# Moving the x, h1 and Wz transposes from the tensor engine to DMA spreads plus 32×32 vector transposes in a two-layer recurrence

A Trainium2 kernel in raw Bass, reviewed for correctness before it was run.

## The reference

~~~python
import numpy as np
import jax
import jax.numpy as jnp
def _softmax(x, axis=-1):
    return jax.nn.softmax(x, axis=axis)
def _gelu(x):
    return jax.nn.gelu(x, approximate=True)
def _silu(x):
    return jax.nn.silu(x)
def _sigmoid(x):
    return jax.nn.sigmoid(x)
def _layernorm(x, axis=-1, eps=1e-05):
    m = jnp.mean(x, axis=axis, keepdims=True)
    v = jnp.var(x, axis=axis, keepdims=True)
    return (x - m) / jnp.sqrt(v + eps)
def _scatter_add(tgt, idx, src, axis=0):
    return tgt.at[idx].add(src)
def _segment_sum(src, seg, n):
    return jax.ops.segment_sum(src, seg, n)
kernel_name = 'mk_cond_resid_d2_seqx_r2_6e4bb0'
def setup_inputs(seed: int=0):
    np.random.seed(seed)
    _w = jnp.asarray
    def _rec_inputs():
        import jax
        import jax.numpy as jnp
        _rk = jax.random.key(seed)
        x = -1.528e-05 + 0.9999 * jax.random.normal(jax.random.fold_in(_rk, 1), (128, 128, 512), jnp.float32)
        _lenS = 128 - jax.random.randint(jax.random.fold_in(_rk, 7), (128,), 0, max(1, 128 // 4) + 1, jnp.int32)
        _lenS2 = 128 - jax.random.randint(jax.random.fold_in(_rk, 8), (128,), 0, max(1, 128 // 4) + 1, jnp.int32)
        cond_1024 = -0.00608245 + 1.00131 * jax.random.normal(jax.random.fold_in(_rk, 11), (128, 512), jnp.float32)
        return (x, cond_1024)
    x, cond_1024 = _rec_inputs()
    def _L0_cond_setup():
        import jax, jax.numpy as jnp
        import numpy as np
        LATENT = 512
        key = jax.random.key(seed)
        k1, k2, k3, k4 = jax.random.split(key, 4)
        B, T, D = (64, 256, LATENT)
        h_t = jax.random.normal(k1, (B, D), dtype=jnp.float32)
        z = jax.random.normal(k2, (B, T, D), dtype=jnp.float32)
        bound = 1.0 / np.sqrt(2 * D)
        W = jax.random.uniform(k3, (D, 2 * D), minval=-bound, maxval=bound, dtype=jnp.float32)
        b = jax.random.uniform(k4, (D,), minval=-bound, maxval=bound, dtype=jnp.float32)
        alpha = jnp.full((D,), 0.1, dtype=jnp.float32)
        return {'h_t': h_t, 'z': z, 'W': W, 'b': b, 'alpha': alpha}
    _L0_cond_all = _L0_cond_setup()
    _L0_cond_in = {k: v for k, v in _L0_cond_all.items() if k in ('W', 'b', 'alpha')}
    del _L0_cond_all
    def _L1_cond_setup():
        import jax, jax.numpy as jnp
        import numpy as np
        N, T, D, H = (64, 256, 512, 512)
        key = jax.random.key(seed)
        k1, k2, k3, k4 = jax.random.split(key, 4)
        x = jax.random.normal(k1, (N, T, D), dtype=jnp.float32)
        h0 = jax.random.normal(k2, (N, H), dtype=jnp.float32)
        Wx = jax.random.normal(k3, (D, H), dtype=jnp.float32) / jnp.sqrt(jnp.float32(D))
        Wh = jax.random.normal(k4, (H, H), dtype=jnp.float32) / jnp.sqrt(jnp.float32(H))
        b = jnp.zeros((H,), dtype=jnp.float32)
        return {'x': x, 'h0': h0, 'Wx': Wx, 'Wh': Wh, 'b': b}
    _L1_cond_all = _L1_cond_setup()
    _L1_cond_in = {k: v for k, v in _L1_cond_all.items() if k in ('Wx', 'Wh', 'b')}
    del _L1_cond_all
    return {'x': x, 'cond_1024': cond_1024, 'L0_cond_W': _L0_cond_in['W'], 'L0_cond_b': _L0_cond_in['b'], 'L0_cond_alpha': _L0_cond_in['alpha'], 'L1_cond_Wx': _L1_cond_in['Wx'], 'L1_cond_Wh': _L1_cond_in['Wh'], 'L1_cond_b': _L1_cond_in['b']}
def reference(x, cond_1024, L0_cond_W, L0_cond_b, L0_cond_alpha, L1_cond_Wx, L1_cond_Wh, L1_cond_b):
    import jax
    import jax.numpy as jnp
    def _L0_cond_ref(h_t, z, W, b, alpha):
        import jax, jax.numpy as jnp
        import numpy as np
        LATENT = 512
        D = h_t.shape[-1]
        Wh = W[:, :D]
        Wz = W[:, D:]
        leak = 1.0 - alpha
        def step(h, z_t):
            gate = jax.nn.sigmoid(h @ Wh.T + z_t @ Wz.T + b)
            h_new = jnp.tanh(h * leak + gate * z_t)
            return (h_new, h_new)
        _, hs = jax.lax.scan(step, h_t, jnp.swapaxes(z, 0, 1))
        return jnp.swapaxes(hs, 0, 1)
    def _L1_cond_ref(x, h0, Wx, Wh, b):
        import jax, jax.numpy as jnp
        import numpy as np
        N, T, D, H = (64, 256, 512, 512)
        xw = jnp.einsum('ntd,dh->nth', x, Wx) + b
        def step(prev_h, xw_t):
            next_h = jnp.tanh(xw_t + prev_h @ Wh)
            return (next_h, next_h)
        _, hs = jax.lax.scan(step, h0, jnp.swapaxes(xw, 0, 1))
        return jnp.swapaxes(hs, 0, 1)
    x = x + _L0_cond_ref(cond_1024, x, L0_cond_W, L0_cond_b, L0_cond_alpha)
    x = x + _L1_cond_ref(x, cond_1024, L1_cond_Wx, L1_cond_Wh, L1_cond_b)
    return x
_drawn_inputs = setup_inputs
def setup_inputs(seed=0):
    import zlib
    import numpy as np
    out = dict(_drawn_inputs(seed))
    spreads = {'L0_cond_alpha': (0.10000000149011612, 0.6), 'L1_cond_b': (0.0, 0.1)}
    factors = {'L0_cond_b': 26.719}
    for name, (base, spread) in spreads.items():
        noise = np.random.default_rng([zlib.crc32(name.encode()), seed]).standard_normal(out[name].shape)
        drawn = base * np.exp(spread * noise) if base else spread * noise
        out[name] = jnp.asarray(drawn.astype(out[name].dtype))
    for name, factor in factors.items():
        out[name] = (out[name] * factor).astype(out[name].dtype)
    return out
~~~

## The kernel before

This version passed the check below.

~~~python
from contextlib import ExitStack
import concourse.bass as bass
from concourse import mybir
F32 = mybir.dt.float32
F32R = mybir.dt.float32r
ALU = mybir.AluOpType
ACT = mybir.ActivationFunctionType
P = 128
CH = 2
RING = 2 * CH
DMA_INC = 16
def cond_recurrences(nc: bass.Bass, x, cond, W0, b0, alpha, Wx, Wh1, b1, out):
    B, T, D = x.shape
    K = D // P
    LOOPS = (T - 2) // RING
    CHUNKS = T // CH
    assert B == P and D % P == 0 and D <= 512 and T % RING == 0
    with ExitStack() as ctx:
        def sb(name, shape, dt=F32):
            return ctx.enter_context(nc.sbuf_tensor(name, shape, dt))
        def bank(name):
            return ctx.enter_context(nc.psum_tensor(name, [P, D], F32))
        def sem(name):
            return ctx.enter_context(nc.semaphore(name))
        ident = sb("ident", [P, P])
        bias0 = sb("bias0", [P, D])
        bias1 = sb("bias1", [P, D])
        leak = sb("leak", [P, D])
        w0_rows = [sb(f"w0_rows_{n}", [P, K, D]) for n in ("wz", "wh0")]
        w1_raw = [sb(f"w1_raw_{n}", [P, K, D]) for n in ("wx", "wh1")]
        wz, wh0, wx, wh1 = [[sb(f"{n}_{part}", [P, K, D], F32R) for part in ("hi", "lo")]
                            for n in ("wz", "wh0", "wx", "wh1")]
        xs = sb("xs", [P, RING, D])
        outs = sb("outs", [P, RING, D])
        h_init = sb("h_init", [P, D])
        pre0 = sb("pre0", [P, D])
        gate = sb("gate", [P, D])
        gated = sb("gated", [P, D])
        leaked = sb("leaked", [P, D])
        arg0 = sb("arg0", [P, D])
        h0 = sb("h0", [P, 2, D])
        x1 = sb("x1", [P, 2, D])
        pre1 = sb("pre1", [P, D])
        h1 = sb("h1", [P, 2, D])
        xT = sb("xT", [P, 2, D])
        x1T = sb("x1T", [P, D])
        xT_hi, xT_lo = sb("xT_hi", [P, D], F32R), sb("xT_lo", [P, D], F32R)
        x1T_hi, x1T_lo = sb("x1T_hi", [P, D], F32R), sb("x1T_lo", [P, D], F32R)
        h0T_hi, h0T_lo = sb("h0T_hi", [P, D], F32R), sb("h0T_lo", [P, D], F32R)
        h1T_hi, h1T_lo = sb("h1T_hi", [P, D], F32R), sb("h1T_lo", [P, D], F32R)
        acc0 = [bank(f"acc0_{i}") for i in range(2)]
        acc1 = [bank(f"acc1_{i}") for i in range(2)]
        turn_x, turn_h0, turn_h1 = bank("turn_x"), bank("turn_h0"), bank("turn_h1")
        turn_w = [bank("turn_w"), *acc1]
        ident_zeroed, ident_ready = sem("ident_zeroed"), sem("ident_ready")
        vec_loaded = sem("vec_loaded")
        leak_ready = sem("leak_ready")
        cond_loaded = sem("cond_loaded")
        w_loaded = {n: sem(f"{n}_loaded") for n in ("wz", "wh0", "wx", "wh1")}
        w0_turned, w0_hi_made, w0_lo_made = sem("w0_turned"), sem("w0_hi_made"), sem("w0_lo_made")
        w1_hi_made, w1_lo_made = sem("w1_hi_made"), sem("w1_lo_made")
        x_loaded = [sem(f"x_loaded_{i}") for i in range(2)]
        stored = [sem(f"stored_{i}") for i in range(2)]
        x_turned, xT_copied = sem("x_turned"), sem("xT_copied")
        xT_hi_made, xT_lo_made = sem("xT_hi_made"), sem("xT_lo_made")
        acc0_done, pre0_made = sem("acc0_done"), sem("pre0_made")
        gate_made, gated_made, leaked_made = sem("gate_made"), sem("gated_made"), sem("leaked_made")
        arg0_made, h0_made = sem("arg0_made"), sem("h0_made")
        h0_turned, h0T_hi_made, h0T_lo_made = sem("h0_turned"), sem("h0T_hi_made"), sem("h0T_lo_made")
        x1T_made, x1T_hi_made, x1T_lo_made = sem("x1T_made"), sem("x1T_hi_made"), sem("x1T_lo_made")
        x1_made = sem("x1_made")
        acc1_done, pre1_made, h1_made = sem("acc1_done"), sem("pre1_made"), sem("h1_made")
        h1_turned, h1T_hi_made, h1T_lo_made = sem("h1_turned"), sem("h1T_hi_made"), sem("h1T_lo_made")
        out_made = sem("out_made")
        def slots(eng, slot, last):
            for s in range(RING + 1):
                slot(0, s)
            with eng.Fori(1, LOOPS) as q:
                for j in range(1, RING + 1):
                    slot(q, j)
            for s in range(LOOPS * RING + 1, last + 1):
                slot(0, s)
        def from_on(first, q, j):
            return not isinstance(q, int) or j >= first
        def before(end, q, j):
            return not isinstance(q, int) or j < end
        block = ctx.enter_context(nc.Block())
        @block.sync
        def _(sp):
            def load_x(c, parity):
                sp.dma_start(xs[:, parity * CH:(parity + 1) * CH, :],
                             x[:, bass.ds(c * CH, CH), :]).then_inc(x_loaded[parity], DMA_INC)
            def store(c, parity):
                sp.dma_start(out[:, bass.ds(c * CH, CH), :],
                             outs[:, parity * CH:(parity + 1) * CH, :]).then_inc(stored[parity], DMA_INC)
            load_x(0, 0)
            sp.dma_start(h_init[:, :], cond).then_inc(cond_loaded, DMA_INC)
            for n, half in (("wz", 1), ("wh0", 0)):
                sp.dma_start(w0_rows[1 - half][:, :, :], W0[:, half * D:(half + 1) * D].rearrange(
                    "(j p) d -> p j d", p=P)).then_inc(w_loaded[n], DMA_INC)
            for dst, src in ((leak, alpha), (bias0, b0), (bias1, b1)):
                sp.dma_start(dst[:, :], src.partition_broadcast(P)).then_inc(vec_loaded, DMA_INC)
            load_x(1, 1)
            for n, dst, src in (("wx", w1_raw[0], Wx), ("wh1", w1_raw[1], Wh1)):
                sp.dma_start(dst[:, :, :], src.rearrange("(k p) n -> p k n", p=P)).then_inc(w_loaded[n], DMA_INC)
            def chunk(q, parity, more):
                c = q * 2 + parity
                if more:
                    sp.wait_ge(x1_made, c * CH + CH)
                    load_x(c + 2, parity)
                sp.wait_ge(out_made, c * CH + CH)
                store(c, parity)
            with sp.Fori(0, CHUNKS // 2 - 1) as q:
                for parity in range(2):
                    chunk(q, parity, True)
            for parity in range(2):
                chunk(CHUNKS // 2 - 1, parity, False)
            for parity in range(2):
                sp.wait_ge(stored[parity], DMA_INC * (CHUNKS // 2))
        @block.tensor
        def _(pe):
            def turn(dst, src):
                for k in range(K):
                    mm = nc.tensor.transpose(dst[:, k * P:(k + 1) * P], src[:, k * P:(k + 1) * P], ident[:, :])
                return mm
            def product(acc, left_hi, left_lo, w, opens, closes, lo_made, lo_count):
                for k in range(K):
                    for n, part in enumerate(w):
                        nc.tensor.matmul(acc[:, :], left_hi[:, k * P:(k + 1) * P], part[:, k, :],
                                         start=opens and k == 0 and n == 0, stop=False)
                pe.wait_ge(lo_made, lo_count)
                for k in range(K):
                    mm = nc.tensor.matmul(acc[:, :], left_lo[:, k * P:(k + 1) * P], w[0][:, k, :],
                                          start=False, stop=closes and k == K - 1)
                return mm
            def turn_step_x(q, j):
                if j % CH == 0:
                    pe.wait_ge(x_loaded[j // CH % 2], (q + j // RING + 1) * DMA_INC)
                if from_on(1, q, j):
                    pe.wait_ge(xT_copied, q * RING + j)
                turn(turn_x, xs[:, j % RING, :]).then_inc(x_turned, 1)
            def input0(q, j):
                pe.wait_ge(xT_hi_made, q * RING + j + 1)
                if from_on(2, q, j):
                    pe.wait_ge(pre0_made, q * RING + j - 1)
                product(acc0[j % 2], xT_hi, xT_lo, wz, True, False, xT_lo_made, q * RING + j + 1)
            def slot(q, j):
                s = q * RING + j
                if before(T, q, j):
                    pe.wait_ge(h0T_hi_made, s + 1)
                    product(acc0[j % 2], h0T_hi, h0T_lo, wh0, False, True,
                            h0T_lo_made, s + 1).then_inc(acc0_done, 1)
                    if before(T - 1, q, j):
                        turn_step_x(q, j + 1)
                if from_on(1, q, j):
                    pe.wait_ge(x1T_hi_made, s)
                    if not from_on(2, q, j):
                        pe.wait_ge(w1_lo_made, K)
                    if from_on(3, q, j):
                        pe.wait_ge(pre1_made, s - 2)
                    product(acc1[(j - 1) % 2], x1T_hi, x1T_lo, wx, True, False, x1T_lo_made, s)
                    pe.wait_ge(h1T_hi_made, s)
                    product(acc1[(j - 1) % 2], h1T_hi, h1T_lo, wh1, False, True,
                            h1T_lo_made, s).then_inc(acc1_done, 1)
                if before(T, q, j):
                    pe.wait_ge(h0_made, s + 1)
                    if from_on(1, q, j):
                        pe.wait_ge(x1T_made, s)
                    turn(turn_h0, h0[:, j % 2, :]).then_inc(h0_turned, 1)
                    if before(T - 1, q, j):
                        input0(q, j + 1)
                if from_on(1, q, j) and before(T, q, j):
                    pe.wait_ge(h1_made, s)
                    turn(turn_h1, h1[:, (j - 1) % 2, :]).then_inc(h1_turned, 1)
            pe.wait_ge(ident_ready, 1)
            turn_step_x(0, 0)
            pe.wait_ge(cond_loaded, DMA_INC)
            turn(turn_h0, h_init).then_inc(h0_turned, 1)
            turn(turn_h1, h_init).then_inc(h1_turned, 1)
            for g in range(2 * K):
                if g % K == 0:
                    pe.wait_ge(w_loaded["wh0" if g else "wz"], DMA_INC)
                if g >= len(turn_w):
                    pe.wait_ge(w0_lo_made, g - len(turn_w) + 1)
                k = g % K
                for jo in range(K):
                    mm = nc.tensor.transpose(turn_w[g % len(turn_w)][:, jo * P:(jo + 1) * P],
                                             w0_rows[g // K][:, jo, k * P:(k + 1) * P], ident[:, :])
                mm.then_inc(w0_turned, 1)
            pe.wait_ge(w0_lo_made, K)
            input0(0, 0)
            pe.wait_ge(w0_lo_made, 2 * K)
            slots(pe, slot, T)
        @block.scalar
        def _(act):
            def copy_xT(q, j):
                act.wait_ge(x_turned, q * RING + j + 1)
                if from_on(2, q, j):
                    act.wait_ge(x1T_made, q * RING + j - 1)
                nc.scalar.activation(xT[:, j % 2, :], turn_x[:, :], ACT.Copy).then_inc(xT_copied, 1)
            def slot(q, j):
                s = q * RING + j
                if before(T, q, j):
                    if before(T - 1, q, j):
                        copy_xT(q, j + 1)
                    act.wait_ge(pre0_made, s + 1)
                    nc.scalar.activation(gate[:, :], pre0[:, :], ACT.Sigmoid).then_inc(gate_made, 1)
                    act.wait_ge(arg0_made, s + 1)
                    nc.scalar.activation(h0[:, j % 2, :], arg0[:, :], ACT.Tanh).then_inc(h0_made, 1)
                    act.wait_ge(h0_turned, s + 2)
                    nc.scalar.activation(h0T_hi[:, :], turn_h0[:, :], ACT.Copy).then_inc(h0T_hi_made, 1)
                if from_on(1, q, j):
                    act.wait_ge(pre1_made, s)
                    if from_on(3, q, j):
                        act.wait_ge(out_made, s - 2)
                    nc.scalar.activation(h1[:, (j - 1) % 2, :], pre1[:, :], ACT.Tanh).then_inc(h1_made, 1)
                if before(T, q, j):
                    act.wait_ge(x1T_made, s + 1)
                    nc.scalar.activation(x1T_hi[:, :], x1T[:, :], ACT.Copy).then_inc(x1T_hi_made, 1)
                if from_on(1, q, j) and before(T, q, j):
                    act.wait_ge(h1_turned, s + 1)
                    nc.scalar.activation(h1T_hi[:, :], turn_h1[:, :], ACT.Copy).then_inc(h1T_hi_made, 1)
                if not from_on(1, q, j):
                    for w, raw, n in ((wx, w1_raw[0], "wx"), (wh1, w1_raw[1], "wh1")):
                        act.wait_ge(w_loaded[n], DMA_INC)
                        for k in range(0, K, 2):
                            nc.scalar.activation(w[0][:, k:k + 2, :], raw[:, k:k + 2, :],
                                                 ACT.Copy).then_inc(w1_hi_made, 1)
            copy_xT(0, 0)
            act.wait_ge(h0_turned, 1)
            nc.scalar.activation(h0T_hi[:, :], turn_h0[:, :], ACT.Copy).then_inc(h0T_hi_made, 1)
            act.wait_ge(h1_turned, 1)
            nc.scalar.activation(h1T_hi[:, :], turn_h1[:, :], ACT.Copy).then_inc(h1T_hi_made, 1)
            for g in range(2 * K):
                act.wait_ge(w0_turned, g + 1)
                nc.scalar.activation((wh0 if g // K else wz)[0][:, g % K, :], turn_w[g % len(turn_w)][:, :],
                                     ACT.Copy).then_inc(w0_hi_made, 1)
            slots(act, slot, T)
        @block.vector
        def _(dve):
            def low_part(lo, whole, hi, done):
                nc.vector.tensor_tensor(lo, whole, hi.bitcast(F32), ALU.subtract).then_inc(done, 1)
            def xT_high(q, j):
                dve.wait_ge(xT_copied, q * RING + j + 1)
                nc.vector.tensor_copy(xT_hi[:, :], xT[:, j % 2, :]).then_inc(xT_hi_made, 1)
            def xT_low(q, j):
                dve.wait_ge(xT_hi_made, q * RING + j + 1)
                low_part(xT_lo[:, :], xT[:, j % 2, :], xT_hi[:, :], xT_lo_made)
            def slot(q, j):
                s = q * RING + j
                if before(T, q, j):
                    more = before(T - 1, q, j)
                    dve.wait_ge(acc0_done, s + 1)
                    nc.vector.tensor_tensor(pre0[:, :], acc0[j % 2][:, :], bias0[:, :],
                                            ALU.add).then_inc(pre0_made, 1)
                    if more:
                        xT_high(q, j + 1)
                    dve.wait_ge(gate_made, s + 1)
                    nc.vector.tensor_tensor(gated[:, :], gate[:, :], xs[:, j % RING, :],
                                            ALU.mult).then_inc(gated_made, 1)
                    dve.wait_ge(gated_made, s + 1)
                    dve.wait_ge(leaked_made, s + 1)
                    nc.vector.tensor_tensor(arg0[:, :], leaked[:, :], gated[:, :],
                                            ALU.add).then_inc(arg0_made, 1)
                    if more:
                        xT_low(q, j + 1)
                if from_on(1, q, j):
                    dve.wait_ge(acc1_done, s)
                    nc.vector.tensor_tensor(pre1[:, :], acc1[(j - 1) % 2][:, :], bias1[:, :],
                                            ALU.add).then_inc(pre1_made, 1)
                if before(T, q, j):
                    dve.wait_ge(h0T_hi_made, s + 2)
                    low_part(h0T_lo[:, :], turn_h0[:, :], h0T_hi[:, :], h0T_lo_made)
                    nc.vector.tensor_tensor(x1T[:, :], turn_h0[:, :], xT[:, j % 2, :],
                                            ALU.add).then_inc(x1T_made, 1)
                    dve.wait_ge(x1T_hi_made, s + 1)
                    low_part(x1T_lo[:, :], x1T[:, :], x1T_hi[:, :], x1T_lo_made)
                if from_on(1, q, j) and before(T, q, j):
                    dve.wait_ge(h1T_hi_made, s + 1)
                    low_part(h1T_lo[:, :], turn_h1[:, :], h1T_hi[:, :], h1T_lo_made)
                if not from_on(1, q, j):
                    n = 0
                    for w, raw in ((wx, w1_raw[0]), (wh1, w1_raw[1])):
                        for k in range(0, K, 2):
                            n += 1
                            dve.wait_ge(w1_hi_made, n)
                            low_part(w[1][:, k:k + 2, :], raw[:, k:k + 2, :], w[0][:, k:k + 2, :], w1_lo_made)
            xT_high(0, 0)
            xT_low(0, 0)
            dve.wait_ge(h0T_hi_made, 1)
            low_part(h0T_lo[:, :], turn_h0[:, :], h0T_hi[:, :], h0T_lo_made)
            dve.wait_ge(h1T_hi_made, 1)
            low_part(h1T_lo[:, :], turn_h1[:, :], h1T_hi[:, :], h1T_lo_made)
            for g in range(2 * K):
                dve.wait_ge(w0_hi_made, g + 1)
                w = wh0 if g // K else wz
                low_part(w[1][:, g % K, :], turn_w[g % len(turn_w)][:, :], w[0][:, g % K, :], w0_lo_made)
            dve.wait_ge(vec_loaded, 3 * DMA_INC)
            nc.vector.tensor_scalar(leak[:, :], leak[:, :], -1.0, 1.0, ALU.mult, ALU.add).then_inc(leak_ready, 1)
            slots(dve, slot, T)
        @block.gpsimd
        def _(pool):
            nc.gpsimd.memset(ident[:, :], 0.0).then_inc(ident_zeroed, 1)
            pool.wait_ge(ident_zeroed, 1)
            nc.gpsimd.affine_select(out=ident[:, :], in_=ident[:, :], compare_op=ALU.not_equal, fill=1.0,
                                    base=0, pattern=[[-1, P]], channel_multiplier=1).then_inc(ident_ready, 1)
            pool.wait_ge(cond_loaded, DMA_INC)
            pool.wait_ge(leak_ready, 1)
            nc.gpsimd.tensor_tensor(leaked[:, :], h_init[:, :], leak[:, :], ALU.mult).then_inc(leaked_made, 1)
            def slot(q, j):
                s = q * RING + j
                if before(T, q, j):
                    pool.wait_ge(h0_made, s + 1)
                    if before(T - 1, q, j):
                        nc.gpsimd.tensor_tensor(leaked[:, :], h0[:, j % 2, :], leak[:, :],
                                                ALU.mult).then_inc(leaked_made, 1)
                    if from_on(2, q, j):
                        pool.wait_ge(out_made, s - 1)
                    nc.gpsimd.tensor_tensor(x1[:, j % 2, :], xs[:, j % RING, :], h0[:, j % 2, :],
                                            ALU.add).then_inc(x1_made, 1)
                if from_on(1, q, j):
                    m = j - 1
                    pool.wait_ge(h1_made, s)
                    pool.wait_ge(x1_made, s)
                    if m % CH == 0 and from_on(2 * CH, q, m):
                        pool.wait_ge(stored[m // CH % 2], (q + m // RING) * DMA_INC)
                    nc.gpsimd.tensor_tensor(outs[:, m % RING, :], x1[:, m % 2, :], h1[:, m % 2, :],
                                            ALU.add).then_inc(out_made, 1)
            slots(pool, slot, T)
_INS = ["x", "cond_1024", "L0_cond_W", "L0_cond_b", "L0_cond_alpha", "L1_cond_Wx", "L1_cond_Wh", "L1_cond_b"]
def kernel(**inputs):
    import numpy as _np
    import concourse.bacc as _bacc
    from concourse import mybir as _mybir
    from concourse.bass_utils import run_bass_kernel_spmd as _run
    nc = _bacc.Bacc("TRN2", target_bir_lowering=False, num_devices=1)
    arrays, args = {}, []
    for name in _INS:
        a = _np.ascontiguousarray(inputs[name])
        arrays[f"in_{name}_dram"] = a
        args.append(nc.dram_tensor(f"in_{name}_dram", a.shape, _mybir.dt.from_np(a.dtype),
                                   kind="ExternalInput").ap())
    args.append(nc.dram_tensor("out_dram", inputs["x"].shape, _mybir.dt.float32, kind="ExternalOutput").ap())
    cond_recurrences(nc, *args)
    r = _run(nc, [arrays], core_ids=[0])
    return r.results[0]["out_dram"]
~~~

## The change

The change frees the tensor and scalar engines from transposing x and h1 at every step. The sync engine spreads each row block over four 32-partition quadrants by DMA. One vector transpose of 32×32 blocks then yields the left operand in a permuted feature order, and Wx, Wh1 and Wz are laid out in that same order. Only h0, on the critical path, and the one-time Wh0 setup keep the tensor-engine transpose, and the sync engine now runs the same slot schedule as the other engines.

~~~diff
--- before.py
+++ after.py
@@ -5,17 +5,19 @@
 F32R = mybir.dt.float32r
 ALU = mybir.AluOpType
 ACT = mybir.ActivationFunctionType
 P = 128
+QUAD = 32
+NQ = P // QUAD
 CH = 2
 RING = 2 * CH
 DMA_INC = 16
 def cond_recurrences(nc: bass.Bass, x, cond, W0, b0, alpha, Wx, Wh1, b1, out):
     B, T, D = x.shape
     K = D // P
     LOOPS = (T - 2) // RING
     CHUNKS = T // CH
-    assert B == P and D % P == 0 and D <= 512 and T % RING == 0
+    assert B == P and D == NQ * P and T % RING == 0
     with ExitStack() as ctx:
         def sb(name, shape, dt=F32):
             return ctx.enter_context(nc.sbuf_tensor(name, shape, dt))
         def bank(name):
@@ -25,13 +27,18 @@
         ident = sb("ident", [P, P])
         bias0 = sb("bias0", [P, D])
         bias1 = sb("bias1", [P, D])
         leak = sb("leak", [P, D])
-        w0_rows = [sb(f"w0_rows_{n}", [P, K, D]) for n in ("wz", "wh0")]
+        wh0_rows = sb("wh0_rows", [P, K, D])
+        wzq = sb("wzq", [P, K, D])
+        wzT = sb("wzT", [P, K, D])
         w1_raw = [sb(f"w1_raw_{n}", [P, K, D]) for n in ("wx", "wh1")]
         wz, wh0, wx, wh1 = [[sb(f"{n}_{part}", [P, K, D], F32R) for part in ("hi", "lo")]
                             for n in ("wz", "wh0", "wx", "wh1")]
         xs = sb("xs", [P, RING, D])
+        xq = sb("xq", [P, 2, NQ, CH, P])
+        x1q = sb("x1q", [P, D])
+        h1q = sb("h1q", [P, D])
         outs = sb("outs", [P, RING, D])
         h_init = sb("h_init", [P, D])
         pre0 = sb("pre0", [P, D])
         gate = sb("gate", [P, D])
@@ -41,37 +48,40 @@
         h0 = sb("h0", [P, 2, D])
         x1 = sb("x1", [P, 2, D])
         pre1 = sb("pre1", [P, D])
         h1 = sb("h1", [P, 2, D])
-        xT = sb("xT", [P, 2, D])
+        xT = sb("xT", [P, D])
+        h1T = sb("h1T", [P, D])
         x1T = sb("x1T", [P, D])
         xT_hi, xT_lo = sb("xT_hi", [P, D], F32R), sb("xT_lo", [P, D], F32R)
         x1T_hi, x1T_lo = sb("x1T_hi", [P, D], F32R), sb("x1T_lo", [P, D], F32R)
         h0T_hi, h0T_lo = sb("h0T_hi", [P, D], F32R), sb("h0T_lo", [P, D], F32R)
         h1T_hi, h1T_lo = sb("h1T_hi", [P, D], F32R), sb("h1T_lo", [P, D], F32R)
         acc0 = [bank(f"acc0_{i}") for i in range(2)]
         acc1 = [bank(f"acc1_{i}") for i in range(2)]
-        turn_x, turn_h0, turn_h1 = bank("turn_x"), bank("turn_h0"), bank("turn_h1")
+        turn_h0 = bank("turn_h0")
         turn_w = [bank("turn_w"), *acc1]
         ident_zeroed, ident_ready = sem("ident_zeroed"), sem("ident_ready")
         vec_loaded = sem("vec_loaded")
         leak_ready = sem("leak_ready")
         cond_loaded = sem("cond_loaded")
         w_loaded = {n: sem(f"{n}_loaded") for n in ("wz", "wh0", "wx", "wh1")}
-        w0_turned, w0_hi_made, w0_lo_made = sem("w0_turned"), sem("w0_hi_made"), sem("w0_lo_made")
+        wz_turned, wz_hi_made, wz_lo_made = sem("wz_turned"), sem("wz_hi_made"), sem("wz_lo_made")
+        wh0_turned, wh0_hi_made, wh0_lo_made = sem("wh0_turned"), sem("wh0_hi_made"), sem("wh0_lo_made")
         w1_hi_made, w1_lo_made = sem("w1_hi_made"), sem("w1_lo_made")
         x_loaded = [sem(f"x_loaded_{i}") for i in range(2)]
+        xq_loaded = [sem(f"xq_loaded_{i}") for i in range(2)]
         stored = [sem(f"stored_{i}") for i in range(2)]
-        x_turned, xT_copied = sem("x_turned"), sem("xT_copied")
+        x_turned = sem("x_turned")
         xT_hi_made, xT_lo_made = sem("xT_hi_made"), sem("xT_lo_made")
         acc0_done, pre0_made = sem("acc0_done"), sem("pre0_made")
         gate_made, gated_made, leaked_made = sem("gate_made"), sem("gated_made"), sem("leaked_made")
         arg0_made, h0_made = sem("arg0_made"), sem("h0_made")
         h0_turned, h0T_hi_made, h0T_lo_made = sem("h0_turned"), sem("h0T_hi_made"), sem("h0T_lo_made")
-        x1T_made, x1T_hi_made, x1T_lo_made = sem("x1T_made"), sem("x1T_hi_made"), sem("x1T_lo_made")
+        x1_spread, x1_turned, x1T_hi_made, x1T_lo_made = sem("x1_spread"), sem("x1_turned"), sem("x1T_hi_made"), sem("x1T_lo_made")
         x1_made = sem("x1_made")
         acc1_done, pre1_made, h1_made = sem("acc1_done"), sem("pre1_made"), sem("h1_made")
-        h1_turned, h1T_hi_made, h1T_lo_made = sem("h1_turned"), sem("h1T_hi_made"), sem("h1T_lo_made")
+        h1_spread, h1_turned, h1T_hi_made, h1T_lo_made = sem("h1_spread"), sem("h1_turned"), sem("h1T_hi_made"), sem("h1T_lo_made")
         out_made = sem("out_made")
         def slots(eng, slot, last):
             for s in range(RING + 1):
                 slot(0, s)
@@ -83,39 +93,71 @@
         def from_on(first, q, j):
             return not isinstance(q, int) or j >= first
         def before(end, q, j):
             return not isinstance(q, int) or j < end
+        def in_quadrant(rows, q):
+            return rows[..., q * P:(q + 1) * P]
         block = ctx.enter_context(nc.Block())
         @block.sync
         def _(sp):
-            def load_x(c, parity):
+            def load_x(first, parity):
                 sp.dma_start(xs[:, parity * CH:(parity + 1) * CH, :],
-                             x[:, bass.ds(c * CH, CH), :]).then_inc(x_loaded[parity], DMA_INC)
-            def store(c, parity):
-                sp.dma_start(out[:, bass.ds(c * CH, CH), :],
+                             x[:, bass.ds(first, CH), :]).then_inc(x_loaded[parity], DMA_INC)
+            def load_xq(first, parity):
+                for q in range(NQ):
+                    sp.dma_start(xq[q * QUAD:(q + 1) * QUAD, parity].rearrange("b r t f -> b (r t) f"),
+                                 in_quadrant(x[:, bass.ds(first, CH), :], q)).then_inc(xq_loaded[parity], DMA_INC)
+            def store(first, parity):
+                sp.dma_start(out[:, bass.ds(first, CH), :],
                              outs[:, parity * CH:(parity + 1) * CH, :]).then_inc(stored[parity], DMA_INC)
+            def spread(dst, rows, done):
+                for q in range(NQ):
+                    sp.dma_start(dst[q * QUAD:(q + 1) * QUAD, :].rearrange("b (r f) -> b r f", r=NQ),
+                                 in_quadrant(rows, q)).then_inc(done, DMA_INC)
+            def held(step):
+                return step if isinstance(step, int) else sp.snap(step)
+            def slot(q, j):
+                s = q * RING + j
+                load = j % CH == CH - 1 and before(T - 2 * CH, q, j)
+                stores = from_on(1, q, j) and (j - 1) % CH == CH - 1
+                if load:
+                    load_from = held(s + 1 + CH)
+                if stores:
+                    store_from = held(s - CH)
+                if before(T, q, j):
+                    sp.wait_ge(x1_made, s + 1)
+                    if from_on(1, q, j):
+                        sp.wait_ge(x1_turned, s)
+                    spread(x1q, x1[:, j % 2, :], x1_spread)
+                if load:
+                    load_x(load_from, j // CH % 2)
+                    load_xq(load_from, j // CH % 2)
+                if from_on(1, q, j) and before(T, q, j):
+                    sp.wait_ge(h1_made, s)
+                    sp.wait_ge(h1_turned, s)
+                    spread(h1q, h1[:, (j - 1) % 2, :], h1_spread)
+                if stores:
+                    sp.wait_ge(out_made, s)
+                    store(store_from, (j - 1) // CH % 2)
+            load_xq(0, 0)
+            for jo in range(K):
+                for q in range(NQ):
+                    sp.dma_start(wzq[q * QUAD:(q + 1) * QUAD, jo, :].rearrange("b (r f) -> b r f", r=NQ),
+                                 in_quadrant(W0[jo * P:(jo + 1) * P, D:2 * D], q)).then_inc(w_loaded["wz"], DMA_INC)
+            sp.dma_start(h_init[:, :], cond).then_inc(cond_loaded, DMA_INC)
+            sp.dma_start(wh0_rows[:, :, :], W0[:, 0:D].rearrange("(j p) d -> p j d", p=P)
+                         ).then_inc(w_loaded["wh0"], DMA_INC)
             load_x(0, 0)
-            sp.dma_start(h_init[:, :], cond).then_inc(cond_loaded, DMA_INC)
-            for n, half in (("wz", 1), ("wh0", 0)):
-                sp.dma_start(w0_rows[1 - half][:, :, :], W0[:, half * D:(half + 1) * D].rearrange(
-                    "(j p) d -> p j d", p=P)).then_inc(w_loaded[n], DMA_INC)
             for dst, src in ((leak, alpha), (bias0, b0), (bias1, b1)):
                 sp.dma_start(dst[:, :], src.partition_broadcast(P)).then_inc(vec_loaded, DMA_INC)
-            load_x(1, 1)
+            spread(h1q, cond, h1_spread)
+            load_xq(CH, 1)
+            load_x(CH, 1)
             for n, dst, src in (("wx", w1_raw[0], Wx), ("wh1", w1_raw[1], Wh1)):
-                sp.dma_start(dst[:, :, :], src.rearrange("(k p) n -> p k n", p=P)).then_inc(w_loaded[n], DMA_INC)
-            def chunk(q, parity, more):
-                c = q * 2 + parity
-                if more:
-                    sp.wait_ge(x1_made, c * CH + CH)
-                    load_x(c + 2, parity)
-                sp.wait_ge(out_made, c * CH + CH)
-                store(c, parity)
-            with sp.Fori(0, CHUNKS // 2 - 1) as q:
-                for parity in range(2):
-                    chunk(q, parity, True)
-            for parity in range(2):
-                chunk(CHUNKS // 2 - 1, parity, False)
+                for q in range(NQ):
+                    sp.dma_start(dst[q * QUAD:(q + 1) * QUAD, :, :], src[q * P:(q + 1) * P, :].rearrange(
+                        "(c f) n -> f c n", f=QUAD)).then_inc(w_loaded[n], DMA_INC)
+            slots(sp, slot, T)
             for parity in range(2):
                 sp.wait_ge(stored[parity], DMA_INC * (CHUNKS // 2))
         @block.tensor
         def _(pe):
@@ -132,14 +174,8 @@
                 for k in range(K):
                     mm = nc.tensor.matmul(acc[:, :], left_lo[:, k * P:(k + 1) * P], w[0][:, k, :],
                                           start=False, stop=closes and k == K - 1)
                 return mm
-            def turn_step_x(q, j):
-                if j % CH == 0:
-                    pe.wait_ge(x_loaded[j // CH % 2], (q + j // RING + 1) * DMA_INC)
-                if from_on(1, q, j):
-                    pe.wait_ge(xT_copied, q * RING + j)
-                turn(turn_x, xs[:, j % RING, :]).then_inc(x_turned, 1)
             def input0(q, j):
                 pe.wait_ge(xT_hi_made, q * RING + j + 1)
                 if from_on(2, q, j):
                     pe.wait_ge(pre0_made, q * RING + j - 1)
@@ -149,10 +185,8 @@
                 if before(T, q, j):
                     pe.wait_ge(h0T_hi_made, s + 1)
                     product(acc0[j % 2], h0T_hi, h0T_lo, wh0, False, True,
                             h0T_lo_made, s + 1).then_inc(acc0_done, 1)
-                    if before(T - 1, q, j):
-                        turn_step_x(q, j + 1)
                 if from_on(1, q, j):
                     pe.wait_ge(x1T_hi_made, s)
                     if not from_on(2, q, j):
                         pe.wait_ge(w1_lo_made, K)
@@ -164,138 +198,143 @@
                             h1T_lo_made, s).then_inc(acc1_done, 1)
                 if before(T, q, j):
                     pe.wait_ge(h0_made, s + 1)
                     if from_on(1, q, j):
-                        pe.wait_ge(x1T_made, s)
+                        pe.wait_ge(h0T_lo_made, s + 1)
                     turn(turn_h0, h0[:, j % 2, :]).then_inc(h0_turned, 1)
                     if before(T - 1, q, j):
                         input0(q, j + 1)
-                if from_on(1, q, j) and before(T, q, j):
-                    pe.wait_ge(h1_made, s)
-                    turn(turn_h1, h1[:, (j - 1) % 2, :]).then_inc(h1_turned, 1)
             pe.wait_ge(ident_ready, 1)
-            turn_step_x(0, 0)
             pe.wait_ge(cond_loaded, DMA_INC)
             turn(turn_h0, h_init).then_inc(h0_turned, 1)
-            turn(turn_h1, h_init).then_inc(h1_turned, 1)
-            for g in range(2 * K):
-                if g % K == 0:
-                    pe.wait_ge(w_loaded["wh0" if g else "wz"], DMA_INC)
-                if g >= len(turn_w):
-                    pe.wait_ge(w0_lo_made, g - len(turn_w) + 1)
-                k = g % K
+            pe.wait_ge(w_loaded["wh0"], DMA_INC)
+            for k in range(K):
+                if k >= len(turn_w):
+                    pe.wait_ge(wh0_lo_made, k - len(turn_w) + 1)
                 for jo in range(K):
-                    mm = nc.tensor.transpose(turn_w[g % len(turn_w)][:, jo * P:(jo + 1) * P],
-                                             w0_rows[g // K][:, jo, k * P:(k + 1) * P], ident[:, :])
-                mm.then_inc(w0_turned, 1)
-            pe.wait_ge(w0_lo_made, K)
+                    mm = nc.tensor.transpose(turn_w[k % len(turn_w)][:, jo * P:(jo + 1) * P],
+                                             wh0_rows[:, jo, k * P:(k + 1) * P], ident[:, :])
+                mm.then_inc(wh0_turned, 1)
+            pe.wait_ge(wz_lo_made, K)
             input0(0, 0)
-            pe.wait_ge(w0_lo_made, 2 * K)
+            pe.wait_ge(wh0_lo_made, K)
             slots(pe, slot, T)
         @block.scalar
         def _(act):
-            def copy_xT(q, j):
-                act.wait_ge(x_turned, q * RING + j + 1)
-                if from_on(2, q, j):
-                    act.wait_ge(x1T_made, q * RING + j - 1)
-                nc.scalar.activation(xT[:, j % 2, :], turn_x[:, :], ACT.Copy).then_inc(xT_copied, 1)
-            def slot(q, j):
-                s = q * RING + j
-                if before(T, q, j):
-                    if before(T - 1, q, j):
-                        copy_xT(q, j + 1)
+            def slot(q, j):
+                s = q * RING + j
+                if before(T, q, j):
                     act.wait_ge(pre0_made, s + 1)
                     nc.scalar.activation(gate[:, :], pre0[:, :], ACT.Sigmoid).then_inc(gate_made, 1)
                     act.wait_ge(arg0_made, s + 1)
+                    if from_on(2, q, j):
+                        act.wait_ge(x1_made, s - 1)
                     nc.scalar.activation(h0[:, j % 2, :], arg0[:, :], ACT.Tanh).then_inc(h0_made, 1)
                     act.wait_ge(h0_turned, s + 2)
                     nc.scalar.activation(h0T_hi[:, :], turn_h0[:, :], ACT.Copy).then_inc(h0T_hi_made, 1)
                 if from_on(1, q, j):
                     act.wait_ge(pre1_made, s)
                     if from_on(3, q, j):
                         act.wait_ge(out_made, s - 2)
+                        act.wait_ge(h1_spread, (s - 1) * NQ * DMA_INC)
                     nc.scalar.activation(h1[:, (j - 1) % 2, :], pre1[:, :], ACT.Tanh).then_inc(h1_made, 1)
-                if before(T, q, j):
-                    act.wait_ge(x1T_made, s + 1)
-                    nc.scalar.activation(x1T_hi[:, :], x1T[:, :], ACT.Copy).then_inc(x1T_hi_made, 1)
-                if from_on(1, q, j) and before(T, q, j):
-                    act.wait_ge(h1_turned, s + 1)
-                    nc.scalar.activation(h1T_hi[:, :], turn_h1[:, :], ACT.Copy).then_inc(h1T_hi_made, 1)
                 if not from_on(1, q, j):
                     for w, raw, n in ((wx, w1_raw[0], "wx"), (wh1, w1_raw[1], "wh1")):
-                        act.wait_ge(w_loaded[n], DMA_INC)
+                        act.wait_ge(w_loaded[n], NQ * DMA_INC)
                         for k in range(0, K, 2):
                             nc.scalar.activation(w[0][:, k:k + 2, :], raw[:, k:k + 2, :],
                                                  ACT.Copy).then_inc(w1_hi_made, 1)
-            copy_xT(0, 0)
             act.wait_ge(h0_turned, 1)
             nc.scalar.activation(h0T_hi[:, :], turn_h0[:, :], ACT.Copy).then_inc(h0T_hi_made, 1)
-            act.wait_ge(h1_turned, 1)
-            nc.scalar.activation(h1T_hi[:, :], turn_h1[:, :], ACT.Copy).then_inc(h1T_hi_made, 1)
-            for g in range(2 * K):
-                act.wait_ge(w0_turned, g + 1)
-                nc.scalar.activation((wh0 if g // K else wz)[0][:, g % K, :], turn_w[g % len(turn_w)][:, :],
-                                     ACT.Copy).then_inc(w0_hi_made, 1)
+            for k in range(K):
+                act.wait_ge(wh0_turned, k + 1)
+                nc.scalar.activation(wh0[0][:, k, :], turn_w[k % len(turn_w)][:, :],
+                                     ACT.Copy).then_inc(wh0_hi_made, 1)
+            act.wait_ge(wz_turned, K)
+            for c in range(K):
+                nc.scalar.activation(wz[0][:, c, :], wzT[:, c, :], ACT.Copy).then_inc(wz_hi_made, 1)
             slots(act, slot, T)
         @block.vector
         def _(dve):
             def low_part(lo, whole, hi, done):
                 nc.vector.tensor_tensor(lo, whole, hi.bitcast(F32), ALU.subtract).then_inc(done, 1)
-            def xT_high(q, j):
-                dve.wait_ge(xT_copied, q * RING + j + 1)
-                nc.vector.tensor_copy(xT_hi[:, :], xT[:, j % 2, :]).then_inc(xT_hi_made, 1)
-            def xT_low(q, j):
-                dve.wait_ge(xT_hi_made, q * RING + j + 1)
-                low_part(xT_lo[:, :], xT[:, j % 2, :], xT_hi[:, :], xT_lo_made)
+            def turn_quadrants(dst, src, done):
+                nc.vector.transpose(dst.rearrange("p c (b r) -> p r c b", r=NQ), src).then_inc(done, 1)
+            def pieces(turned):
+                return turned[:, :].rearrange("p (c b) -> p c b", c=K)
+            def split(hi, lo, whole, hi_made, lo_made, n):
+                nc.vector.tensor_copy(hi[:, :], whole[:, :]).then_inc(hi_made, 1)
+                dve.wait_ge(hi_made, n)
+                low_part(lo[:, :], whole[:, :], hi[:, :], lo_made)
+            def turn_x(q, j):
+                if j % CH == 0:
+                    dve.wait_ge(xq_loaded[j // CH % 2], (q + j // RING + 1) * NQ * DMA_INC)
+                turn_quadrants(pieces(xT), xq[:, j // CH % 2, :, j % CH, :].rearrange(
+                    "p r (c f) -> p r c f", f=QUAD), x_turned)
+            def split_x(q, j):
+                dve.wait_ge(x_turned, q * RING + j + 1)
+                split(xT_hi, xT_lo, xT, xT_hi_made, xT_lo_made, q * RING + j + 1)
+            def by_row(quadrants):
+                return quadrants.rearrange("p (r c f) -> p r c f", r=NQ, f=QUAD)
+            def turn_and_split_h1(n):
+                dve.wait_ge(h1_spread, (n + 1) * NQ * DMA_INC)
+                turn_quadrants(pieces(h1T), by_row(h1q[:, :]), h1_turned)
+                dve.wait_ge(h1_turned, n + 1)
+                split(h1T_hi, h1T_lo, h1T, h1T_hi_made, h1T_lo_made, n + 1)
             def slot(q, j):
                 s = q * RING + j
                 if before(T, q, j):
                     more = before(T - 1, q, j)
                     dve.wait_ge(acc0_done, s + 1)
                     nc.vector.tensor_tensor(pre0[:, :], acc0[j % 2][:, :], bias0[:, :],
                                             ALU.add).then_inc(pre0_made, 1)
                     if more:
-                        xT_high(q, j + 1)
+                        turn_x(q, j + 1)
                     dve.wait_ge(gate_made, s + 1)
+                    if j % CH == 0:
+                        dve.wait_ge(x_loaded[j // CH % 2], (q + j // RING + 1) * DMA_INC)
                     nc.vector.tensor_tensor(gated[:, :], gate[:, :], xs[:, j % RING, :],
                                             ALU.mult).then_inc(gated_made, 1)
                     dve.wait_ge(gated_made, s + 1)
                     dve.wait_ge(leaked_made, s + 1)
                     nc.vector.tensor_tensor(arg0[:, :], leaked[:, :], gated[:, :],
                                             ALU.add).then_inc(arg0_made, 1)
                     if more:
-                        xT_low(q, j + 1)
+                        split_x(q, j + 1)
                 if from_on(1, q, j):
                     dve.wait_ge(acc1_done, s)
                     nc.vector.tensor_tensor(pre1[:, :], acc1[(j - 1) % 2][:, :], bias1[:, :],
                                             ALU.add).then_inc(pre1_made, 1)
                 if before(T, q, j):
                     dve.wait_ge(h0T_hi_made, s + 2)
                     low_part(h0T_lo[:, :], turn_h0[:, :], h0T_hi[:, :], h0T_lo_made)
-                    nc.vector.tensor_tensor(x1T[:, :], turn_h0[:, :], xT[:, j % 2, :],
-                                            ALU.add).then_inc(x1T_made, 1)
-                    dve.wait_ge(x1T_hi_made, s + 1)
-                    low_part(x1T_lo[:, :], x1T[:, :], x1T_hi[:, :], x1T_lo_made)
+                    dve.wait_ge(x1_spread, (s + 1) * NQ * DMA_INC)
+                    turn_quadrants(pieces(x1T), by_row(x1q[:, :]), x1_turned)
+                    dve.wait_ge(x1_turned, s + 1)
+                    split(x1T_hi, x1T_lo, x1T, x1T_hi_made, x1T_lo_made, s + 1)
                 if from_on(1, q, j) and before(T, q, j):
-                    dve.wait_ge(h1T_hi_made, s + 1)
-                    low_part(h1T_lo[:, :], turn_h1[:, :], h1T_hi[:, :], h1T_lo_made)
+                    turn_and_split_h1(s)
                 if not from_on(1, q, j):
                     n = 0
                     for w, raw in ((wx, w1_raw[0]), (wh1, w1_raw[1])):
                         for k in range(0, K, 2):
                             n += 1
                             dve.wait_ge(w1_hi_made, n)
                             low_part(w[1][:, k:k + 2, :], raw[:, k:k + 2, :], w[0][:, k:k + 2, :], w1_lo_made)
-            xT_high(0, 0)
-            xT_low(0, 0)
+            turn_x(0, 0)
+            split_x(0, 0)
+            for jo in range(K):
+                dve.wait_ge(w_loaded["wz"], (jo + 1) * NQ * DMA_INC)
+                turn_quadrants(wzT[:, :, jo * P:(jo + 1) * P], by_row(wzq[:, jo, :]), wz_turned)
             dve.wait_ge(h0T_hi_made, 1)
             low_part(h0T_lo[:, :], turn_h0[:, :], h0T_hi[:, :], h0T_lo_made)
-            dve.wait_ge(h1T_hi_made, 1)
-            low_part(h1T_lo[:, :], turn_h1[:, :], h1T_hi[:, :], h1T_lo_made)
-            for g in range(2 * K):
-                dve.wait_ge(w0_hi_made, g + 1)
-                w = wh0 if g // K else wz
-                low_part(w[1][:, g % K, :], turn_w[g % len(turn_w)][:, :], w[0][:, g % K, :], w0_lo_made)
+            for k in range(K):
+                dve.wait_ge(wh0_hi_made, k + 1)
+                low_part(wh0[1][:, k, :], turn_w[k % len(turn_w)][:, :], wh0[0][:, k, :], wh0_lo_made)
+            for c in range(K):
+                dve.wait_ge(wz_hi_made, c + 1)
+                low_part(wz[1][:, c, :], wzT[:, c, :], wz[0][:, c, :], wz_lo_made)
+            turn_and_split_h1(0)
             dve.wait_ge(vec_loaded, 3 * DMA_INC)
             nc.vector.tensor_scalar(leak[:, :], leak[:, :], -1.0, 1.0, ALU.mult, ALU.add).then_inc(leak_ready, 1)
             slots(dve, slot, T)
         @block.gpsimd
@@ -310,15 +349,17 @@
             def slot(q, j):
                 s = q * RING + j
                 if before(T, q, j):
                     pool.wait_ge(h0_made, s + 1)
-                    if before(T - 1, q, j):
-                        nc.gpsimd.tensor_tensor(leaked[:, :], h0[:, j % 2, :], leak[:, :],
-                                                ALU.mult).then_inc(leaked_made, 1)
+                    if j % CH == 0:
+                        pool.wait_ge(x_loaded[j // CH % 2], (q + j // RING + 1) * DMA_INC)
                     if from_on(2, q, j):
                         pool.wait_ge(out_made, s - 1)
                     nc.gpsimd.tensor_tensor(x1[:, j % 2, :], xs[:, j % RING, :], h0[:, j % 2, :],
                                             ALU.add).then_inc(x1_made, 1)
+                    if before(T - 1, q, j):
+                        nc.gpsimd.tensor_tensor(leaked[:, :], h0[:, j % 2, :], leak[:, :],
+                                                ALU.mult).then_inc(leaked_made, 1)
                 if from_on(1, q, j):
                     m = j - 1
                     pool.wait_ge(h1_made, s)
                     pool.wait_ge(x1_made, s)
~~~

## The check

The check is the build for the chip, then a run in the instruction-level simulator with its race detector on. The run must end, and the outputs must be finite and agree with the reference within bounds. The ways it can end:

A. it passes
B. a data race: two accesses to the same memory (SBUF, PSUM or DRAM) that nothing orders, a PSUM bank conflict among them
C. a semaphore race: a wait that different increments can meet, or an increment or clear that is not ordered with a wait and can change what the wait sees
D. deadlock or hang: instructions wait on each other for ever, whether the build finds the cycle, the simulator stops, or the run times out
E. NaN or inf turns up in an output or on the way
F. wrong values: finite, but they differ from the reference by more than the check allows
G. a read of memory that was never written or still holds another tile's data, or an access out of bounds
H. the build refuses the kernel: no space, an operand or instruction that the hardware rules do not allow, or a check of the builder such as low-precision accumulation
I. the chip stops the program with an error

## The review, before the run

**Layout.** `spread` pairs source row 4b+r with destination (b, r). After `turn_quadrants`, partition 32q+f, chunk c, column 4b+r holds feature 128q+32c+f of batch 4b+r. Wx and Wh1 are loaded with `"(c f) n -> f c n"` into partitions 32q+f, and wzT has the same order. The contraction therefore matches. h0T and wh0 keep the plain order.

**Space.** SBUF comes to about 187 KiB per partition, and PSUM uses six banks. All of xq, x1q, h1q and wzq is written before it is read.

**xs and xq reload.** SP waits `x1_made` ≥ s+1. That implies h0, arg0 and gated of step s, and through `split_x` also `x_turned` ≥ s+1. Loads at odd s up to 123 fetch `first = s+3`, ending at 126. Safe.

**x1q and x1.** SP waits `x1_turned` ≥ s before it overwrites x1q. Pool rewrites x1[s%2] only after out of step s-2. That step needed h1, hence x1T, hence the completed spread. Safe.

**h1q and h1.** DVE waits (s+1)·64, which is the initial spread plus slots 1..s. ACT waits (s-1)·64 before it reuses h1. The next group is issued only after `h1_turned`, so it cannot stand in for the earlier one. ACT's wait does run beside that later group's increments, which is a lesser worry.

**Single xT, x1T, h1T.** `acc0_done` and `acc1_done` follow PE's waits on the lo counts, so earlier DVE reads and PE reads are finished. pre1 reuse is covered through `h1_spread`, whose DMA was issued after `h1_made`.

**h0.** `act.wait_ge(x1_made, s - 1)` covers Pool's x1 read, and `leaked_made` through arg0 covers the other read.

**turn_h0.** PE waits both h0T counts before it rewrites the bank.

**Stores.** There are 64 chunks, 32 per parity, and the final waits match.

**Deadlock.** Slots 0 and 1 and the setup were walked. Every wait points to an earlier slot or an earlier stage of the same slot, and no cycle was found.

**Wz load, the place that deserves the least trust.** SP issues sixteen DMAs back to back, four per `jo`. All carry `.then_inc(w_loaded["wz"], DMA_INC)`, for a total of 256.

DVE does not wait for 256. It runs `dve.wait_ge(w_loaded["wz"], (jo + 1) * NQ * DMA_INC)`, so it waits for 64, 128, 192 and then 256, and reads `wzq[:, jo, :]` after each. Nothing separates the four groups on SP, so all sixteen may be in flight at the first wait.

The Trainium skill, "DMA: Bandwidth & Descriptors", says that DMAs from one issuing engine do not complete in FIFO order. It also says that a semaphore shared by DMAs in flight can reach a count from a later DMA's increments. Each of these transfers uses 16 engines, since 16 divides both 128 and 32. Four engines that finish all sixteen transfers early give 4·16 = 64 while the other twelve have not delivered jo = 0.

The waits at 64, 128 and 192 can therefore be met by different sets of increments. Only the wait at 256 is sound.

The other grouped loads differ. `vec_loaded`, wx, wh1, `xq_loaded` and both spreads are awaited at the full count of everything issued so far, or their next group is held back by a consumer's semaphore. A detector that orders DMAs on one queue would accept the wz waits. One that treats each DMA as independent would reject them as a semaphore race, before any wrong value appears.

**Builder.** `spread` gives `dma_start` a [32, 4, 128] destination and a [128, 128] source. Element counts agree, and no SBUF side steps partitions in a later dimension, but acceptance of unequal shapes is not shown. The fp32 vector transpose with a strided three-dimensional output is also new here.

**Numerics.** The hi/lo split is unchanged. Only the summation order and the engine that adds x1 differ.

Chances: A 0.26, B 0.05, C 0.55, D 0.02, E 0.01, F 0.02, G 0.01, H 0.07, I 0.01.

Forecast: C.

## The result

The version failed with a semaphore race.

~~~text
SemaphoreRace: DVE (I-1339) waits for semaphore $105 wz_loaded >= 64, which can be met by SP (I-56) (incremented it to 16), SP (I-57) (incremented it to 32), SP (I-58) (incremented it to 48), SP (I-59) (incremented it to 64) and also by SP (I-60) (incremented it to 80), SP (I-61) (incremented it to 96), SP (I-62) (incremented it to 112), SP (I-63) (incremented it to 128): on hardware the wait may pass after either.
~~~

## The repair

A later version passed the same check. Against the failing version:

~~~diff
--- before.py
+++ after.py
@@ -64,7 +64,8 @@
         vec_loaded = sem("vec_loaded")
         leak_ready = sem("leak_ready")
         cond_loaded = sem("cond_loaded")
-        w_loaded = {n: sem(f"{n}_loaded") for n in ("wz", "wh0", "wx", "wh1")}
+        w_loaded = {n: sem(f"{n}_loaded") for n in ("wh0", "wx", "wh1")}
+        wz_loaded = [sem(f"wz_loaded_{j}") for j in range(K)]
         wz_turned, wz_hi_made, wz_lo_made = sem("wz_turned"), sem("wz_hi_made"), sem("wz_lo_made")
         wh0_turned, wh0_hi_made, wh0_lo_made = sem("wh0_turned"), sem("wh0_hi_made"), sem("wh0_lo_made")
         w1_hi_made, w1_lo_made = sem("w1_hi_made"), sem("w1_lo_made")
@@ -116,24 +117,22 @@
             def held(step):
                 return step if isinstance(step, int) else sp.snap(step)
             def slot(q, j):
-                s = q * RING + j
+                s = held(q * RING + j)
+                after_s = held(q * RING + j + 1)
                 load = j % CH == CH - 1 and before(T - 2 * CH, q, j)
                 stores = from_on(1, q, j) and (j - 1) % CH == CH - 1
                 if load:
-                    load_from = held(s + 1 + CH)
+                    load_from = held(q * RING + j + 1 + CH)
                 if stores:
-                    store_from = held(s - CH)
-                if before(T, q, j):
-                    sp.wait_ge(x1_made, s + 1)
-                    if from_on(1, q, j):
-                        sp.wait_ge(x1_turned, s)
+                    store_from = held(q * RING + j - CH)
+                if before(T, q, j):
+                    sp.wait_ge(x1_made, after_s)
                     spread(x1q, x1[:, j % 2, :], x1_spread)
                 if load:
                     load_x(load_from, j // CH % 2)
                     load_xq(load_from, j // CH % 2)
                 if from_on(1, q, j) and before(T, q, j):
                     sp.wait_ge(h1_made, s)
-                    sp.wait_ge(h1_turned, s)
                     spread(h1q, h1[:, (j - 1) % 2, :], h1_spread)
                 if stores:
                     sp.wait_ge(out_made, s)
@@ -142,7 +141,7 @@
             for jo in range(K):
                 for q in range(NQ):
                     sp.dma_start(wzq[q * QUAD:(q + 1) * QUAD, jo, :].rearrange("b (r f) -> b r f", r=NQ),
-                                 in_quadrant(W0[jo * P:(jo + 1) * P, D:2 * D], q)).then_inc(w_loaded["wz"], DMA_INC)
+                                 in_quadrant(W0[jo * P:(jo + 1) * P, D:2 * D], q)).then_inc(wz_loaded[jo], DMA_INC)
             sp.dma_start(h_init[:, :], cond).then_inc(cond_loaded, DMA_INC)
             sp.dma_start(wh0_rows[:, :, :], W0[:, 0:D].rearrange("(j p) d -> p j d", p=P)
                          ).then_inc(w_loaded["wh0"], DMA_INC)
@@ -323,7 +322,7 @@
             turn_x(0, 0)
             split_x(0, 0)
             for jo in range(K):
-                dve.wait_ge(w_loaded["wz"], (jo + 1) * NQ * DMA_INC)
+                dve.wait_ge(wz_loaded[jo], NQ * DMA_INC)
                 turn_quadrants(wzT[:, :, jo * P:(jo + 1) * P], by_row(wzq[:, jo, :]), wz_turned)
             dve.wait_ge(h0T_hi_made, 1)
             low_part(h0T_lo[:, :], turn_h0[:, :], h0T_hi[:, :], h0T_lo_made)
~~~

## Which parts matter

Each of these was run through the same check:

- only the part of the repair at lines 119 to 119 (from `s = q * RING + j`) of the failing version: failed with a semaphore race, as before
- only the part of the repair at lines 136 to 136 (from `sp.wait_ge(h1_turned, s)`) of the failing version: failed with a semaphore race, as before
- the repair without its part at lines 123 to 129 (from `load_from = held(s + 1 + CH)`) of the failing version: passed the check
- the repair without its part at lines 136 to 136 (from `sp.wait_ge(h1_turned, s)`) of the failing version: passed the check

## Why

**The fault.** SP loads Wz with sixteen DMAs in a row, four quadrants for each of four `jo`. Each one ends in `.then_inc(w_loaded["wz"], DMA_INC)`, so a single semaphore runs from 0 to 16·16 = 256. No wait on SP separates one `jo` from the next.

DVE does not wait for 256 before its first read. Its setup loop runs `dve.wait_ge(w_loaded["wz"], (jo + 1) * NQ * DMA_INC)`, which asks for 64, 128, 192 and 256. After each wait it transposes `wzq[:, jo, :]`. The first three are partial counts of a semaphore that later transfers may already be raising.

**How the message arises.** The first four increments, to 16, 32, 48 and 64, are the `jo` = 0 transfers, I-56 to I-59. The next four, to 80, 96, 112 and 128, are the `jo` = 1 transfers, I-60 to I-63.

The wait named is `wz_loaded >= 64`, the one for `jo` = 0. Only issue order would make 64 mean "the first four have landed". The checker does not grant that order: the second group can supply the increments while part of the first is still in flight. It therefore says that the wait may pass after either. By the same reasoning 128 and 192 are unsound, and 256 is sound because it is the total.

**What removes it.** The repair makes `wz_loaded = [sem(f"wz_loaded_{j}") for j in range(K)]`, raises it with `.then_inc(wz_loaded[jo], DMA_INC)`, and waits with `dve.wait_ge(wz_loaded[jo], NQ * DMA_INC)`. Each semaphore now receives exactly four increments of 16, and the wait asks for all 64. No other transfer can contribute. This is a cure, not a silencing: a passed wait now means that those four transfers are complete, and the four groups may still overlap.

**What else changed.** The repair also reworks SP's `slot`. It holds `s` and `after_s` with `held`, and drops `sp.wait_ge(x1_turned, s)` and `sp.wait_ge(h1_turned, s)`.

- The part at line 119 alone, and the part at line 136 alone, both failed as before.
- The repair passed without its part at lines 123 to 129, and again without its part at line 136.

The two dropped waits were redundant. `x1_made` reaching s+1 needs `arg0_made` s+1, which DVE produces after its own `dve.wait_ge(x1_turned, s + 1)` of the slot before, a wait for s. In the same way `h1_made` reaching s needs `pre1_made` s, which follows the `h1_turned` wait in `turn_and_split_h1` of the slot before, or of the setup when s = 1.

**Not settled.** The semaphore split was not run alone. Both passing partial runs contain it and both failing ones lack it. No run has the split without the part at line 119, so the runs do not show whether holding `s` is needed as well. A single wait for 256 before the loop should also cure the fault, at the price of overlap between loading and transposing; not run.

## On a chip

It could do harm: a wait at 64 may pass while part of the `jo` = 0 data is in flight, and DVE would transpose stale bytes into `wzT`, giving wrong Wz weights with no error. This rests on the Trainium skill page "DMA: Bandwidth & Descriptors", which says that completion is not FIFO per issuing engine and reports stale reads on trn2 when DMAs in flight shared a semaphore. No chip run of this kernel is shown.

## The review in hindsight

The review named the fault and the right letter. The deciding step was to set the number of issued increments beside each wait: "All carry `.then_inc(w_loaded["wz"], DMA_INC)`, for a total of 256", against waits at 64, 128, 192 and 256, with "Nothing separates the four groups on SP". It also concluded rightly that only the wait at 256 is sound, and it separated this load from the other grouped loads, which wait for everything issued so far or have their next group held back by a consumer's semaphore.

It left one suspicion open that the code closes. It called ACT's wait on `h1_spread` "a lesser worry" because a later group may be incrementing beside it. That later group is issued only after DVE has passed its own wait for the same count, so the count is already complete. The repaired version keeps that wait and passed. The doubt about unequal shapes in `spread` was likewise answered by the later version, which keeps those DMAs.

## What to carry to other kernels

When one load is split into several DMAs, compare every wait on its semaphore with the total of increments already issued or free to be issued at that moment. A wait below that total is a race unless the awaited count is known to be complete before the later increments are issued, because transfers from one engine need not finish in issue order. Give each separately awaited group its own semaphore, or hold the next group back until the wait for the previous one has passed. Cumulative counts of DMA increments over loop trips need such a hold where a wait asks for less than the total, and a buffer that is reused needs its own check that its readers have finished.
